# A change to a kernel

A Trainium2 kernel in raw Bass. Each change is traced through the code before it is run; then its result is given, and at the end why.

## The inputs

From the reference program:

~~~python
kernel_name = 'mk_decoder_preln_d1_seqx_r4_b5a06d'
~~~

The reference program's inputs, by name, type and shape:

~~~text
x: float32 [8, 256, 512]
ctx_1024: float32 [8, 256, 256]
fside_BxSx2_0: float32 [8, 256, 2]
L0_attn_wqkv: float32 [1536, 512]
L0_attn_wg: float32 [512, 512]
L0_attn_wo: float32 [512, 512]
L0_attn_gn_weight: float32 [8]
L0_attn_gn_bias: float32 [8]
L0_xattn_Wq: float32 [512, 512]
L0_xattn_Wkv: float32 [256, 1024]
L0_xattn_Wout: float32 [512, 512]
L0_xattn_bout: float32 [512]
L0_ffn_gate_w: float32 [8, 512]
L0_ffn_expert_fc1: float32 [8, 352, 512]
L0_ffn_expert_fc2: float32 [8, 352, 512]
L0_ffn_expert_proj: float32 [8, 512, 352]
L0_ffn_shared_fc1: float32 [1408, 512]
L0_ffn_shared_fc2: float32 [1408, 512]
L0_ffn_shared_proj: float32 [512, 1408]
L0_ffn_shared_gate_w: float32 [1, 512]
~~~

## The kernel

This version passes the check below. Parts that the changes do not touch are left out, as marked.

~~~python
from contextlib import ExitStack
import concourse.bass as bass
import numpy as np
from concourse import mybir
FP32 = mybir.dt.float32
FP32R = mybir.dt.float32r
FP16 = mybir.dt.float16
BF16 = mybir.dt.bfloat16
ALU = mybir.AluOpType
ACT = mybir.ActivationFunctionType
AX = mybir.AxisListType
P = 128
B, S, C = 8, 256, 512
NT = B * S // P
TB = S // P
KT = C // P
EPS = 1e-5
RH, RD, ROT = 8, 64, 32
XH, XD, CTXW = 32, 16, 256
# ... lines 20 to 25 left out
def matmul3(nc, out, left, right, start, stop):
    (lh, ll), (rh, rl) = left, right
    nc.tensor.matmul(out, ll, rh, start=start, stop=False)
    nc.tensor.matmul(out, lh, rl, start=False, stop=False)
    return nc.tensor.matmul(out, lh, rh, start=False, stop=stop)
class Chain:
    def __init__(self, engine, sem, per=0, turn=0, base=0):
        self.engine, self.sem, self.per, self.turn, self.base, self.n = engine, sem, per, turn, base, 0
    def step(self, instruction):
        instruction.then_inc(self.sem, 1)
        self.n += 1
        self.engine.wait_ge(self.sem, self.turn * self.per + (self.base + self.n))
def retention(nc, X, x_dram, wa_dram, decay_dram, rot_dram, gn_dram, blk_dram, ident, ident_dram):
    with ExitStack() as mem:
        def sb(name, shape, dt=FP32):
            return mem.enter_context(nc.sbuf_tensor("a_" + name, shape, dt))
# ... lines 42 to 44 left out
        qT, kT = sb("qT", [P, KT, S]), sb("kT", [P, KT, S])
        wh, wl = sb("wh", [P, 5, 2048], FP32R), sb("wl", [P, 5, 2048], FP32R)
        decay = sb("decay", [P, RH, 384])
        rot = sb("rot", [P, TB, 2, 2, ROT])
        gn = sb("gn", [P, 2, KT])
        blk = sb("blk", [P, P])
# ... lines 51 to 53 left out
        two, power = sb("two", [P, 1]), sb("power", [P, 1])
        xh, xl = sb("xh", [P, KT, S], FP32R), sb("xl", [P, KT, S], FP32R)
        qk = sb("qk", [P, 2, TB, C])
        t1, t2 = (xn[:, t, 0:RH * ROT].rearrange("p (h d) -> p h d", h=RH) for t in range(TB))
        vraw = sb("vraw", [P, TB, C])
        graw = sb("graw", [P, KT, S])
        u = sb("u", [P, KT, S])
        gcn = sb("gcn", [P, 2, KT, S])
        gc, n = gcn[:, 0, :, :], gcn[:, 1, :, :]
        zh, zl = sb("zh", [P, KT, S], FP32R), sb("zl", [P, KT, S], FP32R)
        sd = sb("sd", [P, 2, 2, 384])
        gst, gmv = sb("gst", [P, KT, 6]), sb("gmv", [P, KT, 2])
        gsq, gm = sb("gsq", [P, KT, 1]), sb("gm", [P, KT, 2])
# ... lines 67 to 69 left out
        def pb(name, shape):
            return mem.enter_context(nc.psum_tensor("a_" + name, shape, FP32))
        tp = pb("tp", [P, KT, S])
        gemm = pb("gemm", [P, 2, C])
        sc = pb("sc", [P, 2, 512])
        rt = pb("rt", [P, KT, S])
# ... lines 76 to 84 left out
        gemm_done, gemm_act = sem("gemm_done"), sem("gemm_act")
        rot_done, rot_added = sem("rot_done"), sem("rot_added")
        tq_done, tk_done, q_done, k_done = sem("tq_done"), sem("tk_done"), sem("q_done"), sem("k_done")
        sc_done, sd_done = sem("sc_done"), sem("sd_done")
        ret_done, tm_done = sem("ret_done"), sem("tm_done")
        gc_done, u_done, n_done, d_done, mish_done = (sem(k) for k in ("gc_done", "u_done", "n_done", "d_done", "mish_done"))
        gst_done, gmm_done, gmm_read, coef_done = sem("gst_done"), sem("gmm_done"), sem("gmm_read"), sem("coef_done")
        y_done, z_done, zh_done, zl_done = sem("y_done"), sem("z_done"), sem("zh_done"), sem("zl_done")
        wo_done, added = sem("wo_done"), sem("added")
# ... lines 94 to 96 left out
        def _(sp):
            sp.dma_start(X[:, 0:TB, :], x_dram[:, 0:TB, :]).then_inc(x0_in, 16)
            for k in range(NPIECE):
                if k >= 2:
                    sp.wait_ge(wl_done, k - 1)
                sp.dma_start(raw[:, k % 2, :], wa_dram[k, :, :]).then_inc(raw_in[k % 2], 16)
                if k == 1:
                    sp.dma_start(ident[:, :], ident_dram).then_inc(const_in, 16)
                    sp.dma_start(rot[:, :, :, :, :], rot_dram).then_inc(const_in, 16)
                    sp.dma_start(gn[:, :, :], gn_dram).then_inc(const_in, 16)
                    sp.dma_start(blk[:, :], blk_dram).then_inc(const_in, 16)
                    sp.dma_start(decay[:, :, :], decay_dram).then_inc(const_in, 16)
            sp.dma_start(X[:, TB:NT, :], x_dram[:, TB:NT, :]).then_inc(x_in, 16)
        @block.tensor
        def _(pe):
# ... lines 112 to 118 stand in the diff
                last.then_inc(tx_done, 1)
            def gemm_chunk(b, c, first, ks=range(KT)):
                if 0 in ks and (not first or c >= 2):
                    if first:
                        pe.wait_ge(gemm_act, c - 1)
                        pe.wait_ge(rot_done, min(c - 1, 4))
                    else:
                        pe.wait_ge(gemm_act, b * 8 + (c - 1 if c >= 2 else 0))
                        pe.wait_ge(rot_done, b * 4 + (min(c - 1, 4) if c >= 2 else 0))
                        if c < 2:
                            pe.wait_ge(added, b * 2 - 1)
                bank = gemm[:, c % 2, :]
                t, o = c % 2, (c // 2) * C
                for k in ks:
                    if first and c == 0:
                        pe.wait_ge(wl_done, k + 1)
                    last = matmul3(nc, bank, (xh[:, k, t * P:(t + 1) * P], xl[:, k, t * P:(t + 1) * P]),
# ... lines 136 to 143 stand in the diff
                for e in range(2):
                    r = slice(e * RD, (e + 1) * RD)
                    last = nc.tensor.matmul(sc[:, e, S:384], kT[r, p, P:S], qT[r, p, P:S], start=True, stop=True)
# ... lines 147 to 178 stand in the diff
                            pe.wait_ge(xl_done, b + 2)
                        gemm_chunk(b + 1, p, False, (0, 1))
                    if p + 1 < KT:
                        scores(b, p + 1)
                    if nxt:
                        gemm_chunk(b + 1, p, False, (2, 3))
# ... lines 185 to 230 stand in the diff
                nc.vector.tensor_copy(spare[:, :], st[:, 0, 0:1])
                for t in range(TB):
# ... lines 233 to 238 stand in the diff
                for t in range(TB):
                    last = nc.vector.tensor_scalar(xn[:, t, :], X[:, b * TB + t, :], mv[:, t, 0:1], rstd[:, t:t + 1],
                                                   ALU.subtract, ALU.mult)
                last.then_inc(xn_done, 1)
            def x_low(b):
                dve.wait_ge(xh_done, b + 1)
                nc.vector.tensor_tensor(xl[:, :, :], tp[:, :, :], as_f32(xh[:, :, :]), ALU.subtract).then_inc(xl_done, 1)
            def rotate(c, gb, first=False):
                dve.wait_ge(gemm_act, gb * 8 + c + 1)
                if not first or c:
                    dve.wait_ge(rot_added, gb * 4 + c)
                t, which = c % 2, c // 2
                src = gemm[:, c % 2, :].rearrange("p (h d) -> p h d", h=RH)
                cos = rot[:, t, which, 0, :].rearrange("p (o d) -> p o d", o=1).to_broadcast([P, RH, ROT])
                sin = rot[:, t, which, 1, :].rearrange("p (o d) -> p o d", o=1).to_broadcast([P, RH, ROT])
                H = ROT // 2
                nc.vector.tensor_tensor(t1[:, :, :], src[:, :, 0:ROT], cos, ALU.mult)
                nc.vector.tensor_tensor(t2[:, :, 0:H], src[:, :, H:ROT], sin[:, :, 0:H], ALU.mult)
# ... lines 257 to 289 stand in the diff
                own.step(last)
                own.step(nc.vector.tensor_tensor(gsq[:, :, :], gmv[:, :, 0:1], gmv[:, :, 0:1], ALU.mult))
                nc.vector.tensor_copy(gm[:, :, 0:1], gmv[:, :, 0:1])
                nc.vector.tensor_tensor(gm[:, :, 1:2], gmv[:, :, 1:2], gsq[:, :, :], ALU.add).then_inc(gst_done, 1)
# ... lines 294 to 300 stand in the diff
                nc.vector.tensor_scalar(gvar[:, :], gvar[:, :], EPS, None, ALU.add).then_inc(gvar_done, 1)
                dve.wait_ge(gpow_done, b + 1)
# ... lines 303 to 318 stand in the diff
            nc.vector.memset(gm[:, :, :], 0.0).then_inc(added, 1)
            own = Chain(dve, dve_own)
            dve.wait_ge(x0_in, 16)
            def first_norm(b):
                for t in range(TB):
                    tile = X[:, b * TB + t, :]
                    own.step(nc.vector.bn_stats(out=st[:, t, :], in_=tile))
                nc.vector.tensor_copy(spare[:, :], st[:, 0, 0:1])
                for t in range(TB):
                    last = nc.vector.bn_aggr(out=mv[:, t, :], in_=st[:, t, :])
                own.step(last)
                nc.vector.tensor_scalar(var[:, :], mv[:, :, 1], EPS, None, ALU.add).then_inc(var_done, 1)
                dve.wait_ge(rstd_done, b + 1)
                if b:
                    dve.wait_ge(tx_done, b)
                    dve.wait_ge(rot_added, b * 4)
                for t in range(TB):
                    last = nc.vector.tensor_scalar(xn[:, t, :], X[:, b * TB + t, :], mv[:, t, 0:1], rstd[:, t:t + 1],
                                                   ALU.subtract, ALU.mult)
                last.then_inc(xn_done, 1)
            first_norm(0)
            for k in range(NPIECE):
                dve.wait_ge(wh_done, k + 1)
                nc.vector.tensor_tensor(wl[:, k, :], raw[:, k % 2, :], as_f32(wh[:, k, :]), ALU.subtract).then_inc(wl_done, 1)
                if k == 1:
                    x_low(0)
                if k == 3:
                    dve.wait_ge(const_in, 80)
                    for c in range(2):
                        rotate(c, 0, True)
            for c in range(2, 4):
                rotate(c, 0, True)
# ... lines 351 to 361 stand in the diff
                act.wait_ge(gemm_done, gb * 8 + c + 1)
                bank = gemm[:, c % 2, :]
                if c < 4:
                    src = bank.rearrange("p (h d) -> p h d", h=RH)[:, :, ROT:RD]
                    dst = qk[:, c // 2, c % 2, :].rearrange("p (h d) -> p h d", h=RH)[:, :, ROT:RD]
                    nc.scalar.copy(dst, src).then_inc(gemm_act, 1)
                elif c < 6:
                    nc.scalar.copy(vraw[:, c - 4, :], bank).then_inc(gemm_act, 1)
# ... lines 370 to 380 stand in the diff
                    nc.scalar.copy(xh[:, :, :], tp[:, :, :]).then_inc(xh_done, 1)
                act.wait_ge(gc_done, b + 1)
# ... lines 383 to 403 stand in the diff
                if k == 1:
                    act.wait_ge(tx_done, 1)
                    nc.scalar.copy(xh[:, :, :], tp[:, :, :]).then_inc(xh_done, 1)
                if k == 3:
                    chunk_out(0, 0)
                    chunk_out(1, 0)
# ... lines 410 to 416 stand in the diff
            body(B - 1, False)
        @block.gpsimd
        def _(pool):
            def flat(a):
                return a[:, :, :].rearrange("p m s -> p (m s)")
            def root(b):
                pool.wait_ge(var_done, b + 1)
                nc.gpsimd.tensor_tensor(rstd[:, :], var[:, :], power[:, :].to_broadcast([P, TB]), ALU.pow).then_inc(rstd_done, 1)
            def rotated(c, gb):
                pool.wait_ge(rot_done, gb * 4 + c + 1)
# ... lines 427 to 446 stand in the diff
            pool.sem_inc(zl_done, 1)
            pool.sem_inc(ret_done, 2)
            pool.sem_inc(y_done, 1)
            root(0)
            for c in range(4):
                rotated(c, 0)
            root(1)
            with pool.Fori(0, B - 2) as b:
                body(b, True, True)
            body(B - 2, True, False)
            body(B - 1, False, False)
def cross_attention(nc, X, wb_dram, ctx_dram, pos_dram, freq_dram, bout_dram, ident):
    VW = 3 * XD + 1
    TWO_PI = 2.0 * np.pi
    with ExitStack() as mem:
        def sb(name, shape, dt=FP32):
            return mem.enter_context(nc.sbuf_tensor("b_" + name, shape, dt))
        def sem(name):
            return nc.alloc_semaphore("b_" + name)
        wh, wl = sb("wh", [P, 3, 2048], FP32R), sb("wl", [P, 3, 2048], FP32R)
        qs = sb("qs", [P, 2, TB, XH * 64])
        with nc.sbuf_tensor("b_raw", [P, 3, 2048], FP32) as whole:
            raw = [whole[:, k, :] for k in range(3)]
        qT, kT = sb("qT", [P, XH // 2, S], FP32R), sb("kT", [P, XH // 2, S], FP32R)
        xn = sb("xn", [P, TB, C])
        xh, xl = sb("xh", [P, KT, S], FP32R), sb("xl", [P, KT, S], FP32R)
        craw = sb("craw", [P, CKT, S])
        ch, cl = sb("ch", [P, CKT, S], FP32R), sb("cl", [P, CKT, S], FP32R)
        pf = sb("pf", [P, 2, TB * S])
        ph, pl = sb("ph", [P, 4, TB * S], FP16), sb("pl", [P, 4, TB * S], FP16)
# ... lines 477 to 488 left out
        mT = sb("mT", [32, 2, S], FP32R)
        rs, os = sb("rs", [P, TB * 4]), sb("os", [P, TB * 4, XD])
        def pb(name, shape):
            return mem.enter_context(nc.psum_tensor("b_" + name, shape, FP32))
        rt = pb("rt", [P, 4, 512])
        av = pb("av", [P, 2, 512])
        gm = pb("gm", [P, 2, 512])
# ... lines 496 to 514 left out
        for f, step in enumerate((-5, -3, 4, 12)):
# ... lines 516 to 519 left out
        def uses(g, what, n):
# ... lines 521 to 523 left out
            for m, use in enumerate(ORDER):
                if m % 2 == place % 2:
                    more = ahead - use[0] // T + (m <= place)
                    if isinstance(g, int):
                        total += min(max(g + more, 0), B)
# ... lines 529 to 547 left out
        def _(sp):
# ... lines 549 to 555 left out
            def body(b, nxt):
                if nxt:
                    sp.wait_ge(cl_done, b + 1)
                    sp.dma_start(craw[:, :, :], ctx_dram[b + 1, :, :, :]).then_inc(ctx_in, 16)
                for k in range(4):
                    sp.wait_ge(gm_read[BANK["m", k]], uses(b, "m", k))
                    for c in range(2):
                        for e in range(2):
                            row = 64 * e + 48 + c
                            sp.dma_start(as_f32(qT[row:row + 1, 4 * k:4 * k + 4, :]),
                                         as_f32(mT[8 * c + e:8 * c + e + 7:2, k % 2, :])).then_inc(m_moved[k % 2], 16)
# ... lines 567 to 571 left out
        def _(pe):
# ... lines 573 to 658 left out
            def body(b, live):
                for i in range(T):
                    for d, h in heads(i, live, 0):
                        rows(b + d, h)
                    for d, h in heads(i, live, LAGS):
                        logits(b + d, h)
                    for d, h in heads(i, live, LAGV):
                        values(b + d, h)
                    for step, what, n in ORDER:
                        for d in due(i, live, step):
                            use(b + d, what, n)
            bodies(pe, body)
        @block.vector
        def _(dve):
            def statistics(g):
                for t in range(TB):
                    last = nc.vector.bn_stats(out=st[:, t, :], in_=X[:, g * TB + t, :])
                last.then_inc(bn_done, 1)
                dve.wait_ge(bn_done, g * 2 + 1)
                nc.vector.tensor_copy(spare[:, :], st[:, 0, 0:1])
                for t in range(TB):
                    last = nc.vector.bn_aggr(out=mv[:, t, :], in_=st[:, t, :])
                last.then_inc(bn_done, 1)
                dve.wait_ge(bn_done, g * 2 + 2)
                nc.vector.tensor_scalar(var[:, :], mv[:, :, 1], EPS, None, ALU.add).then_inc(var_done, 1)
            def normalize(g):
                dve.wait_ge(rstd_done, g + 1)
                for t in range(TB):
                    last = nc.vector.tensor_scalar(xn[:, t, :], X[:, g * TB + t, :],
                                                   mv[:, t, 0:1], rstd[:, t:t + 1], ALU.subtract, ALU.mult)
                last.then_inc(xn_done, 1)
            def take(g, what, n):
# ... lines 691 to 714 left out
                elif what == "w":
                    dve.wait_ge(gm_mm[bank], uses(g, what, n))
                    tile = X[:, g * TB + n, :]
                    nc.vector.tensor_tensor(tile, src, tile, ALU.add).then_inc(gm_read[bank], 1)
                    dve.wait_ge(gm_read[bank], uses(g, what, n))
                    nc.vector.tensor_tensor(tile, tile, bout[:, :], ALU.add)
            def maximum(g, h):
                dve.wait_ge(row_mm, g * XH + (h + 1))
                nc.vector.tensor_reduce(out=mx[:, :, h], in_=rt[:, h % 2, :].rearrange("p (t s) -> p t s", s=S),
                                        op=ALU.max, axis=AX.X).then_inc(mx_done, 1)
            def negate(g, k):
# ... lines 726 to 732 left out
                nc.vector.tensor_scalar(nm[:, :, 0:8].bitcast(FP32R), part, -1.0, None, ALU.mult).then_inc(nmh_done, 1)
                dve.wait_ge(nmh_done, g * 4 + (k + 1))
                nc.vector.scalar_tensor_tensor(out=nm[:, :, 8:16], in0=part, scalar=-1.0, in1=nm[:, :, 0:8],
                                               op0=ALU.mult, op1=ALU.subtract).then_inc(nm_done, 1)
# ... lines 737 to 740 left out
            def group(g, q):
# ... lines 742 to 746 left out
                nc.vector.reciprocal(rs[:, :], src[:, :, 3 * XD]).then_inc(rs_done, 1)
                dve.wait_ge(rs_done, g * 8 + (q + 1))
                dst = attn[:, :, 64 * q:64 * q + 64].rearrange("p t (h d) -> p t h d", h=4)
                nc.vector.tensor_tensor(dst, os[:, :, :].rearrange("p (t h) d -> p t h d", t=TB),
                                        rs[:, :].rearrange("p (t h o) -> p t h o", t=TB, o=1).to_broadcast([P, TB, 4, XD]),
                                        ALU.mult).then_inc(attn_done, 1)
            def body(b, live):
                for i in range(T):
                    if isinstance(b, int) and b < 0 and i in (8, 9, 10):
                        low_weights(i - 8)
                    if isinstance(b, int) and b < 0 and i == 11:
                        angles()
                    for d in due(i, live, NORM):
                        statistics(b + d)
                    for d in due(i, live, NORM + 3):
                        normalize(b + d)
                    for step, what, n in ORDER:
                        for d in due(i, live, step + 1):
                            take(b + d, what, n)
                    for d, h in heads(i, live, 0):
                        maximum(b + d, h)
                    for k in range(4):
                        for d in due(i, live, 8 * k + 8):
                            negate(b + d, k)
                    for d, h in heads(i, live, LAGS):
                        high_exp(b + d, h)
                    for q in range(8):
                        for d in due(i, live, LAGV + 4 * q + 4):
                            group(b + d, q)
# ... lines 776 to 790 left out
            def low_weights(k):
                dve.wait_ge(wh_done, k + 1)
                nc.vector.tensor_tensor(wl[:, k, :], raw[k], as_f32(wh[:, k, :]), ALU.subtract).then_inc(wl_done, 1)
# ... lines 794 to 796 left out
        def _(act):
            def take(g, what, n):
# ... lines 799 to 803 left out
                if what == "x":
# ... lines 805 to 807 left out
                    nc.scalar.copy(xh[:, :, a], src.rearrange("p (m s) -> p m s", s=P)).then_inc(xh_done, 1)
                elif what == "o":
# ... lines 810 to 812 left out
                    nc.scalar.copy(ah[:, :, a], src.rearrange("p (m s) -> p m s", s=P)).then_inc(ah_done, 1)
                elif what == "v":
                    if not (fresh(g)):
                        act.wait_ge(vpart, g * 6)
                    nc.scalar.copy(vn[:, n * XH:(n + 1) * XH, :].rearrange("p h d -> p (h d)"), src).then_inc(gm_read[bank], 1)
                elif what == "m":
                    if not (fresh(g) and n < 2):
                        act.wait_ge(m_moved[n % 2], g * 128 + n // 2 * 64)
                    nc.scalar.copy(mT[:, n % 2, :], src[0:32, 0:S]).then_inc(gm_read[bank], 1)
# ... lines 822 to 827 left out
            def high_context(g):
                act.wait_ge(ctx_in, g * 16 + 16)
                nc.scalar.copy(ch[:, :, :], craw[:, :, :]).then_inc(ch_done, 1)
# ... lines 831 to 844 left out
            def v_part(g, half, k):
                if k == 0:
                    if not fresh(g):
                        act.wait_ge(av_done, g * XH + (16 * half - 12))
# ... lines 849 to 851 left out
                else:
                    act.wait_ge(vrest, g * 4 + (2 * half + k))
                nc.scalar.copy(of_half(v3, half)[:, :, :, k * XD:(k + 1) * XD], of_half(vn, half)).then_inc(vpart, 1)
# ... lines 855 to 859 left out
            def body(b, live):
                for i in range(T):
                    if isinstance(b, int) and b < 0 and i in (6, 8, 9):
                        k = (6, 8, 9).index(i)
                        act.wait_ge(raw_in[k], 16)
                        nc.scalar.copy(wh[:, k, :], raw[k]).then_inc(wh_done, 1)
                    if isinstance(b, int) and b < 0 and i == 12:
                        act.wait_ge(ang_done, 1)
                        nc.scalar.activation(cs[:, :, :], ang[:, :, :], ACT.Sin).then_inc(cs_done, 1)
                    for step, what, n in ORDER:
                        for d in due(i, live, step + 1):
                            take(b + d, what, n)
                    for d in due(i, live, CONTEXT):
                        high_context(b + d)
                    for (half, k), step in VPART.items():
                        for d in due(i, live, step):
                            v_part(b + d, half, k)
                    for n, step in ROWS.items():
                        for d in due(i, live, step + 2):
                            high_rows(b + d, n)
                    for d, h in heads(i, live, LAGS):
                        exponentials(b + d, h)
# ... lines 882 to 884 left out
        def _(pool):
            def root(g):
                pool.wait_ge(var_done, g + 1)
                nc.gpsimd.tensor_tensor(rstd[:, :], var[:, :], power[:, :].to_broadcast([P, TB]), ALU.pow).then_inc(rstd_done, 1)
# ... lines 889 to 891 left out
            def sum_rows(g, n):
# ... lines 893 to 896 left out
                nc.gpsimd.tensor_tensor(rr[:, :, 8:16], bs[:, 0, :, :], ac[:, 1, :, :], ALU.add).then_inc(summed, 1)
# ... lines 898 to 903 left out
            def v_rest(g, half, k):
                pool.wait_ge(vpart, g * 6 + (3 * half + k + 1))
                v = of_half(vn, half)
                nc.gpsimd.tensor_tensor(v, v, of_half(v3, half)[:, :, :, k * XD:(k + 1) * XD], ALU.subtract).then_inc(vrest, 1)
# ... lines 908 to 910 left out
            def body(b, live):
                for i in range(T):
                    if isinstance(b, int) and b < 0 and i == 8:
                        clear_rows()
                    for d in due(i, live, NORM + 1):
                        root(b + d)
                    for d in due(i, live, CONTEXT + 1):
                        low_context(b + d)
                    for n, step in ROWS.items():
                        for d in due(i, live, step + 2):
                            low_rows(b + d, n)
                        for d in due(i, live, step + 1):
                            sum_rows(b + d, n)
                    for (half, k), step in VPART.items():
                        if k < 2:
                            for d in due(i, live, step + 1):
                                v_rest(b + d, half, k)
                    for d, h in heads(i, live, LAGS):
                        low_exp(b + d, h)
# ... lines 930 to 945 left out
def feed_forward(nc, X, wc_dram, sel_dram, gate_dram, key_dram, ident, out_dram):
    G = NT // 4
    PW = 3 * C
    with ExitStack() as mem:
        def sb(name, shape, dt=FP32):
            return mem.enter_context(nc.sbuf_tensor("c_" + name, shape, dt))
        def pb(name, shape, stack):
            return stack.enter_context(nc.psum_tensor("c_" + name, shape, FP32))
# ... lines 954 to 957 left out
        wh, wl = sb("wh", [P, 4, PW], FP32R), sb("wl", [P, 4, PW], FP32R)
        sel = sb("sel", [32, 4, P], FP32R)
        cT = sb("cT", [32, NT * P], FP32R)
        with nc.sbuf_tensor("c_xn", [P, 4, C], FP32) as xn:
            pass
        with nc.sbuf_tensor("c_cc", [P, NT, P], FP32) as cc:
# ... lines 964 to 978 left out
        with ExitStack() as early:
            tp = pb("tp", [P, 4, C], early)
            rl, rt = pb("rl", [P, C], early), pb("rt", [P, 4, P], early)
# ... lines 982 to 996 left out
        ymm_done, added = sem("ymm_done"), sem("added")
# ... lines 998 to 1002 left out
        def _(sp):
            def piece(f, slot, used):
# ... lines 1005 to 1016 left out
            for g in range(G):
                sp.wait_ge(added, (CH * G + g) * 4 + 5)
                sp.dma_start(out_dram[:, 4 * g:4 * g + 4, :], X[:, 4 * g:4 * g + 4, :]).then_inc(out_done, 16)
            sp.wait_ge(out_done, 16 * G)
        @block.gpsimd
        def _(pool):
# ... lines 1023 to 1036 left out
            for g in range(G):
                pool.wait_ge(var_done, g + 1)
                nc.gpsimd.tensor_tensor(rstd[:, :], var[:, :], power[:, :].to_broadcast([P, 4]), ALU.pow).then_inc(rstd_done, 1)
# ... lines 1040 to 1047 left out
        def _(dve):
# ... lines 1049 to 1051 left out
            dve.sem_inc(added, 1)
            dve.sem_inc(ymm_done, 8)
            def statistics(g):
                for k in range(4):
                    last = nc.vector.bn_stats(out=st[:, k, :], in_=X[:, g * 4 + k, :])
                own.step(last)
                nc.vector.tensor_copy(spare[:, :], st[:, 0, 0:1])
                for k in range(4):
                    last = nc.vector.bn_aggr(out=mv[:, k, :], in_=st[:, k, :])
                own.step(last)
                nc.vector.tensor_scalar(var[:, :], mv[:, :, 1], EPS, None, ALU.add).then_inc(var_done, 1)
            def normalize(g):
                dve.wait_ge(rstd_done, g + 1)
                for k in range(4):
                    if g:
                        dve.wait_ge(tx_done, g * 4 + (k - 3))
                    nc.vector.tensor_scalar(xn[:, k, :], X[:, g * 4 + k, :], mv[:, k, 0:1], rstd[:, k:k + 1],
                                            ALU.subtract, ALU.mult).then_inc(xn_done, 1)
# ... lines 1070 to 1075 left out
            def router_logits(g):
                dve.wait_ge(rt_done, g + 1)
                nc.vector.tensor_copy(L[:, 4 * g:4 * g + 4, :], rt[:, :, 0:16]).then_inc(L_done, 1)
# ... lines 1079 to 1128 left out
            def hidden(n, par):
                dve.wait_ge(s_done, n + 1)
                nc.vector.tensor_tensor(t[:, :], s[:, par, :], fc[:, par, 1, :], ALU.mult).then_inc(t_done, 1)
                dve.wait_ge(t_done, n + 2)
                nc.vector.tensor_tensor(hf[:, par, :], t[:, :], gate[:, :], ALU.mult).then_inc(hf_done, 1)
# ... lines 1134 to 1136 left out
            def add(q, g, k):
                dve.wait_ge(ymm_done, q * 4 + (k + 9))
                tile = X[:, 4 * g + k, :]
                nc.vector.tensor_tensor(tile, tile, yp[:, k % 3, :], ALU.add).then_inc(added, 1)
# ... lines 1141 to 1162 left out
        def _(act):
            act.wait_ge(const_in, 32)
            nc.scalar.copy(gwh[:, :, :], graw[:, :, :]).then_inc(gwh_done, 1)
            def high_x(g):
                for k in range(4):
                    act.wait_ge(tx_done, g * 4 + (k + 1))
                    at = slice((g * 4 + k) * P, (g * 4 + k + 1) * P)
                    nc.scalar.copy(xh[:, :, at], tp[:, k, :].rearrange("p (m s) -> p m s", s=P)).then_inc(xh_done, 1)
# ... lines 1171 to 1204 left out
        def _(pe):
            def transpose_x(g):
                for k in range(4):
                    pe.wait_ge(xn_done, g * 4 + (k + 1))
                    pe.wait_ge(xl_done, g * 4 + (k + 1))
                    for m in range(KT):
                        last = nc.tensor.transpose(tp[:, k, m * P:(m + 1) * P], xn[:, k, m * P:(m + 1) * P], ident[:, :])
                    last.then_inc(tx_done, 1)
# ... lines 1213 to 1275 left out
            with pe.Fori(0, TURNS) as it:
                for qq in range(2 * G):
# ... lines 1278 to 1280 left out
                    nxt = (qq + 1) // G
# ... lines 1282 to 1288 left out
def retention_tables():
# ... lines 1290 to 1292 left out
    decay = np.where(near[:, None, :] >= 0, gamma[None, :, None] ** np.maximum(near, 0)[:, None, :], 0.0)
# ... lines 1294 to 1296 left out
    base = (np.arange(0, ROT, 2) + 0.4 * ROT) / (1.4 * ROT)
# ... lines 1298 to 1305 left out
def layout_retention(i):
# ... lines 1307 to 1310 left out
    decay, rot = retention_tables()
    gn = np.stack([np.repeat(i[k], RD).reshape(KT, P).T for k in ("L0_attn_gn_weight", "L0_attn_gn_bias")], 1)
    blk = np.kron(np.eye(P // RD), np.full((RD, RD), 1.0 / RD)).astype(np.float32)
# ... lines 1314 to 1338 left out
def decoder_layer(nc, ins, out_dram):
    with ExitStack() as mem:
        X = mem.enter_context(nc.sbuf_tensor("residual", [P, NT, C], FP32))
        ident = mem.enter_context(nc.sbuf_tensor("identity", [P, P], FP32))
# ... lines 1343 to 1360 left out
~~~

## The check

Each version is built for the chip and then run in the instruction-level simulator with its race detector on. The run must end, and the outputs must be finite and agree with the reference within bounds. A version can fail by a data race, a semaphore race, a deadlock, NaN or inf, wrong values, a read of memory that it has not written, or a refusal by the build. The simulator fills memory that was never written with NaN and refuses most reads of bytes that still belong to an earlier tile. The race detector takes semaphore waits and drains, with what follows from them, as order. Queue order serves between TensorE's matmuls and transposes, except in the row-tile case below; on another engine it does not order a compute instruction's write after an earlier compute instruction's read, whatever the distance. It also counts as data races, when nothing orders them, two engines on one PSUM bank and 32-partition quadrant, reads included; two matmuls from different row tiles of one tiling mode into one bank and quadrant; and two Pool instructions in which different Q7 cores both read or both write the same 16 partitions, the cores being counted from each operand's start partition. A wait on an engine's compute instruction covers its earlier compute instructions. Most reads of SBUF or PSUM bytes last written under another tensor's name are refused, padding included.

## Change 1, to the kernel above

~~~diff
--- before.py
+++ after.py
@@ -112,7 +112,7 @@
             def transpose_x(b, first):
                 pe.wait_ge(xn_done, b + 1)
                 if not first:
-                    pe.wait_ge(q_done, b)
+                    pe.wait_ge(k_done, b)
                 for t in range(TB):
                     for k in range(KT):
                         last = nc.tensor.transpose(tp[:, k, t * P:(t + 1) * P], xn[:, t, k * P:(k + 1) * P], ident[:, :])
@@ -136,8 +136,13 @@
                                    (wh[:, k, o:o + C], wl[:, k, o:o + C]), k == 0, k == KT - 1)
                 if KT - 1 in ks:
                     last.then_inc(gemm_done, 1)
-            def scores(b, p):
+            def scores(b, p, first=False):
                 pe.wait_ge(sd_done, b * 4 + p + 1)
+                if p == 0:
+                    pe.wait_ge(q_done, b + 1)
+                    pe.wait_ge(k_done, b + 1)
+                    if not first:
+                        pe.wait_ge(z_done, b)
                 for e in range(2):
                     r = slice(e * RD, (e + 1) * RD)
                     nc.tensor.matmul(sc[:, e, 0:S], kT[r, p, 0:P], qT[r, p, :], start=True, stop=True)
@@ -147,32 +152,45 @@
                 last.then_inc(sc_done, 1)
             def ret(b, p):
                 pe.wait_ge(sd_done, b * 4 + p + 2)
+                if p == 0:
+                    pe.wait_ge(y_done, b + 1)
                 for j, at, cols in ((0, slice(0, S), slice(0, S)), (1, slice(P, S), slice(S, 384))):
                     for e in range(2):
                         h = 2 * p + e
                         last = nc.tensor.matmul(rt[e * RD:(e + 1) * RD, p, at], vraw[:, j, h * RD:(h + 1) * RD],
                                                 sd[:, p % 2, e, cols], start=j == 0, stop=j == 1)
                 last.then_inc(ret_done, 1)
-            def transpose_qk(b):
-                pe.wait_ge(rot_added, b * 4 + 4)
-                pe.wait_ge(gemm_act, b * 8 + 8)
+            def transpose_q(b):
+                pe.wait_ge(rot_added, b * 4 + 2)
+                pe.wait_ge(gemm_act, b * 8 + 2)
                 pe.wait_ge(xl_done, b + 1)
-                pe.wait_ge(gmm_read, b + 1)
                 for t in range(TB):
                     for k in range(KT):
                         last = nc.tensor.transpose(tp[:, k, t * P:(t + 1) * P], qk[:, 0, t, k * P:(k + 1) * P], ident[:, :])
                 last.then_inc(tq_done, 1)
-                pe.wait_ge(y_done, b + 1)
+            def transpose_k(b):
+                pe.wait_ge(rot_added, b * 4 + 4)
+                pe.wait_ge(gemm_act, b * 8 + 4)
+                pe.wait_ge(q_done, b + 1)
                 for t in range(TB):
                     for k in range(KT):
-                        last = nc.tensor.transpose(rt[:, k, t * P:(t + 1) * P], qk[:, 1, t, k * P:(k + 1) * P], ident[:, :])
+                        last = nc.tensor.transpose(tp[:, k, t * P:(t + 1) * P], qk[:, 1, t, k * P:(k + 1) * P], ident[:, :])
                 last.then_inc(tk_done, 1)
-            def body(b, nxt):
-                if nxt:
-                    transpose_x(b + 1, False)
-                pe.wait_ge(q_done, b + 1)
-                pe.wait_ge(k_done, b + 1)
-                scores(b, 0)
+            def output(b, alone):
+                pe.wait_ge(zh_done, b + 1)
+                pe.wait_ge(zl_done, b + 2)
+                for t in range(TB):
+                    if alone:
+                        pe.wait_ge(added, b * 2 + 1)
+                    else:
+                        pe.wait_ge(gemm_act, b * 8 + 15 + t)
+                    for k in range(KT):
+                        last = matmul3(nc, gemm[:, t, :], (zh[:, k, t * P:(t + 1) * P], zl[:, k, t * P:(t + 1) * P]),
+                                       (wh[:, 4, k * C:(k + 1) * C], wl[:, 4, k * C:(k + 1) * C]), k == 0, k == KT - 1)
+                    last.then_inc(wo_done, 1)
+            def body(b, lead, nxt, after):
+                if lead:
+                    output(b - 1, False)
                 for p in range(KT):
                     if nxt:
                         if p == 0:
@@ -185,46 +203,44 @@
                     ret(b, p)
                 if nxt:
                     gemm_chunk(b + 1, 4, False)
+                pe.wait_ge(gst_done, b + 1)
+                nc.tensor.matmul(sc[:, 0, 0:2 * KT], blk[:, :], gm[:, :, :], start=True, stop=True).then_inc(gmm_done, 1)
+                if nxt:
+                    transpose_q(b + 1)
                     gemm_chunk(b + 1, 5, False)
-                pe.wait_ge(gst_done, b + 1)
-                nc.tensor.matmul(tp[:, 0, 0:2 * KT], blk[:, :], gm[:, :, :], start=True, stop=True).then_inc(gmm_done, 1)
-                if nxt:
+                    transpose_k(b + 1)
                     gemm_chunk(b + 1, 6, False)
                 pe.wait_ge(mish_done, b + 1)
-                pe.wait_ge(sd_done, b * 4 + 5)
+                pe.wait_ge(gmm_read, b + 2)
                 for t in range(TB):
                     for k in range(KT):
                         last = nc.tensor.transpose(sc[:, k // 2, k % 2 * S + t * P:k % 2 * S + (t + 1) * P],
                                                    mish[:, 2 * t + k // 2, k % 2 * P:(k % 2 + 1) * P], ident[:, :])
                 last.then_inc(tm_done, 1)
+                if after:
+                    transpose_x(b + 2, False)
                 if nxt:
                     gemm_chunk(b + 1, 7, False)
-                    transpose_qk(b + 1)
-                pe.wait_ge(zh_done, b + 1)
-                pe.wait_ge(zl_done, b + 2)
-                for t in range(TB):
-                    if nxt:
-                        pe.wait_ge(gemm_act, b * 8 + 15 + t)
-                    else:
-                        pe.wait_ge(added, b * 2 + 1)
-                    for k in range(KT):
-                        last = matmul3(nc, gemm[:, t, :], (zh[:, k, t * P:(t + 1) * P], zl[:, k, t * P:(t + 1) * P]),
-                                       (wh[:, 4, k * C:(k + 1) * C], wl[:, 4, k * C:(k + 1) * C]), k == 0, k == KT - 1)
-                    last.then_inc(wo_done, 1)
+                    scores(b + 1, 0)
             pe.wait_ge(const_in, 80)
             transpose_x(0, True)
             pe.wait_ge(xl_done, 1)
             for c in range(8):
                 gemm_chunk(0, c, True)
             pe.wait_ge(wl_done, NPIECE)
-            transpose_qk(0)
-            with pe.Fori(0, B - 2) as b:
-                body(b, True)
-            body(B - 2, True)
-            body(B - 1, False)
+            transpose_q(0)
+            transpose_k(0)
+            transpose_x(1, False)
+            scores(0, 0, True)
+            body(0, False, True, True)
+            with pe.Fori(1, B - 2) as b:
+                body(b, True, True, True)
+            body(B - 2, True, True, False)
+            body(B - 1, True, False, False)
+            output(B - 1, True)
         @block.vector
         def _(dve):
-            def layernorm(own, b):
+            def statistics(own, b):
                 for t in range(TB):
                     tile = X[:, b * TB + t, :]
                     own.step(nc.vector.bn_stats(out=st[:, t, :], in_=tile))
@@ -233,6 +249,7 @@
                     last = nc.vector.bn_aggr(out=mv[:, t, :], in_=st[:, t, :])
                 own.step(last)
                 nc.vector.tensor_scalar(var[:, :], mv[:, :, 1], EPS, None, ALU.add).then_inc(var_done, 1)
+            def normalize(b):
                 dve.wait_ge(rstd_done, b + 1)
                 dve.wait_ge(tx_done, b)
                 dve.wait_ge(rot_added, b * 4)
@@ -257,33 +274,58 @@
                 nc.vector.tensor_tensor(t2[:, :, H:ROT], src[:, :, 0:H], sin[:, :, H:ROT], ALU.mult)\
                     .then_inc(rot_done, 1)
             OWN_PROLOGUE, OWN = 3, 12
-            def body(b, nxt, norm, base):
+            def decayed(b, p):
+                dve.wait_ge(sc_done, b * 4 + p + 1)
+                dve.wait_ge(ret_done, b * 4 + p + 1)
+                nc.vector.tensor_tensor(sd[:, p % 2, :, :], sc[:, :, 0:384], decay[:, 2 * p:2 * p + 2, :], ALU.mult)\
+                    .then_inc(sd_done, 1)
+            def reciprocals(pieces):
+                for piece in pieces:
+                    half = d[:, piece // 2, piece % 2 * P:(piece % 2 + 1) * P]
+                    last = nc.vector.reciprocal(half, half)
+                return last
+            def group_stats(b, p):
+                dve.wait_ge(ret_done, b * 4 + p + 3)
+                return nc.vector.bn_stats(out=gst[:, p, :], in_=rt[:, p, :])
+            def add_output(b):
+                for t in range(TB):
+                    dve.wait_ge(wo_done, b * 2 + t + 1)
+                    tile = X[:, b * TB + t, :]
+                    nc.vector.tensor_tensor(tile, tile, gemm[:, t, :], ALU.add).then_inc(added, 1)
+            def body(b, lead, nxt, norm, base):
                 own = Chain(dve, dve_own, 0 if isinstance(b, int) else OWN, b, base)
+                if nxt:
+                    x_low(b + 1)
+                decayed(b, 0)
                 dve.wait_ge(gemm_act, b * 8 + 8)
                 nc.vector.tensor_scalar(gc[:, :, :], graw[:, :, :], 20.0, None, ALU.min).then_inc(gc_done, 1)
+                if lead:
+                    add_output(b - 1)
+                decayed(b, 1)
+                dve.wait_ge(u_done, b + 1)
+                nc.vector.scalar_tensor_tensor(out=n[:, :, :], in0=u[:, :, :], scalar=2.0, in1=u[:, :, :],
+                                               op0=ALU.add, op1=ALU.mult).then_inc(n_done, 1)
                 if nxt:
-                    x_low(b + 1)
-                for p in range(KT):
-                    dve.wait_ge(sc_done, b * 4 + p + 1)
-                    dve.wait_ge(ret_done, b * 4 + p + 1)
-                    nc.vector.tensor_tensor(sd[:, p % 2, :, :], sc[:, :, 0:384], decay[:, 2 * p:2 * p + 2, :], ALU.mult)\
-                        .then_inc(sd_done, 1)
-                    if nxt:
-                        rotate(p, b + 1)
-                    if p == 0:
-                        dve.wait_ge(u_done, b + 1)
-                        nc.vector.scalar_tensor_tensor(out=n[:, :, :], in0=u[:, :, :], scalar=2.0, in1=u[:, :, :],
-                                                       op0=ALU.add, op1=ALU.mult).then_inc(n_done, 1)
-                    if p == 1:
-                        dve.wait_ge(d_done, b + 1)
-                    for piece in {1: (0, 1), 2: (2, 3, 4), 3: (5, 6, 7)}.get(p, ()):
-                        half = d[:, piece // 2, piece % 2 * P:(piece % 2 + 1) * P]
-                        last = nc.vector.reciprocal(half, half)
-                own.step(last)
-                dve.wait_ge(ret_done, b * 4 + 6)
-                for m in range(KT):
-                    last = nc.vector.bn_stats(out=gst[:, m, :], in_=rt[:, m, :])
-                own.step(last)
+                    rotate(0, b + 1)
+                decayed(b, 2)
+                group_stats(b, 0)
+                dve.wait_ge(d_done, b + 1)
+                reciprocals((0, 1))
+                if nxt:
+                    rotate(1, b + 1)
+                if norm:
+                    statistics(own, b + 2)
+                decayed(b, 3)
+                reciprocals((2, 3))
+                group_stats(b, 1)
+                if nxt:
+                    rotate(2, b + 1)
+                reciprocals((4, 5))
+                group_stats(b, 2)
+                own.step(reciprocals((6, 7)))
+                if nxt:
+                    rotate(3, b + 1)
+                own.step(group_stats(b, 3))
                 nc.vector.tensor_copy(spare[:, :], gst[:, 0, 0:1])
                 for m in range(KT):
                     last = nc.vector.bn_aggr(out=gmv[:, m, :], in_=gst[:, m, :])
@@ -294,7 +336,7 @@
                 own.step(nc.vector.tensor_tensor(n[:, :, :], n[:, :, :], d[:, :, :], ALU.mult))
                 nc.vector.tensor_tensor(mish[:, :, :], n[:, :, :], graw[:, :, :], ALU.mult).then_inc(mish_done, 1)
                 dve.wait_ge(gmm_done, b + 1)
-                nc.vector.tensor_copy(gmv[:, :, :], tp[:, 0, 0:2 * KT].rearrange("p (m s) -> p m s", s=2)).then_inc(gmm_read, 1)
+                nc.vector.tensor_copy(gmv[:, :, :], sc[:, 0, 0:2 * KT].rearrange("p (m s) -> p m s", s=2)).then_inc(gmm_read, 1)
                 dve.wait_ge(gmm_read, b + 2)
                 own.step(nc.vector.tensor_tensor(gsq[:, :, :], gmv[:, :, 0:1], gmv[:, :, 0:1], ALU.mult))
                 own.step(nc.vector.tensor_tensor(gvar[:, :], gmv[:, :, 1], gsq[:, :, 0], ALU.subtract))
@@ -303,16 +345,12 @@
                 own.step(nc.vector.tensor_tensor(ga[:, :], gvar[:, :], gn[:, 0, :], ALU.mult))
                 own.step(nc.vector.tensor_tensor(gvar[:, :], gmv[:, :, 0], ga[:, :], ALU.mult))
                 nc.vector.tensor_tensor(gb[:, :], gn[:, 1, :], gvar[:, :], ALU.subtract).then_inc(coef_done, 1)
+                if norm:
+                    normalize(b + 2)
                 dve.wait_ge(y_done, b + 2)
                 dve.wait_ge(tm_done, b + 1)
                 nc.vector.tensor_tensor(z[:, :, :], y[:, :, :], sc[:, :, :].rearrange("p a (b s) -> p (a b) s", s=S), ALU.mult)\
                     .then_inc(z_done, 1)
-                if norm:
-                    layernorm(own, b + 2)
-                for t in range(TB):
-                    dve.wait_ge(wo_done, b * 2 + t + 1)
-                    tile = X[:, b * TB + t, :]
-                    nc.vector.tensor_tensor(tile, tile, gemm[:, t, :], ALU.add).then_inc(added, 1)
                 return base + own.n
             nc.vector.memset(gst[:, :, :], 0.0).then_inc(sd_done, 1)
             nc.vector.memset(gmv[:, :, :], 0.0).then_inc(gmm_read, 1)
@@ -351,11 +389,13 @@
             dve.wait_ge(x_in, 16)
             first_norm(1)
             assert own.n == OWN_PROLOGUE * 2
-            with dve.Fori(0, B - 2) as b:
-                steps = body(b, True, True, OWN_PROLOGUE * 2)
+            steps = body(0, False, True, True, OWN_PROLOGUE * 2)
             assert steps == OWN_PROLOGUE * 2 + OWN, steps - OWN_PROLOGUE * 2
-            steps = body(B - 2, True, False, OWN_PROLOGUE * 2 + (B - 2) * OWN)
-            body(B - 1, False, False, steps)
+            with dve.Fori(1, B - 2) as b:
+                body(b, True, True, True, OWN_PROLOGUE * 2)
+            steps = body(B - 2, True, True, False, OWN_PROLOGUE * 2 + (B - 2) * OWN)
+            body(B - 1, True, False, False, steps)
+            add_output(B - 1)
         @block.scalar
         def _(act):
             def chunk_out(c, gb):
@@ -370,11 +410,12 @@
                 else:
                     g = 2 * (c - 6)
                     nc.scalar.copy(graw[:, g:g + 2, :].rearrange("p m s -> p (m s)"), bank).then_inc(gemm_act, 1)
-            def qk_out(b):
+            def q_out(b):
                 act.wait_ge(tq_done, b + 1)
                 nc.scalar.copy(qT[:, :, :], tp[:, :, :]).then_inc(q_done, 1)
+            def k_out(b):
                 act.wait_ge(tk_done, b + 1)
-                nc.scalar.copy(kT[:, :, :], rt[:, :, :]).then_inc(k_done, 1)
+                nc.scalar.copy(kT[:, :, :], tp[:, :, :]).then_inc(k_done, 1)
             def body(b, nxt):
                 if nxt:
                     act.wait_ge(tx_done, b + 2)
@@ -383,21 +424,23 @@
                 act.wait_ge(zl_done, b + 1)
                 nc.scalar.activation(u[:, :, :], gc[:, :, :], ACT.Exp).then_inc(u_done, 1)
                 if nxt:
-                    for c in range(6):
+                    for c in range(5):
                         chunk_out(c, b + 1)
-                    act.wait_ge(mish_done, b + 1)
-                    chunk_out(6, b + 1)
+                    q_out(b + 1)
                 act.wait_ge(coef_done, b + 1)
                 for m in range(KT):
                     last = nc.scalar.activation(y[:, m, :], rt[:, m, :], ACT.Identity, bias=gb[:, m:m + 1], scale=ga[:, m:m + 1])
                 last.then_inc(y_done, 1)
                 if nxt:
-                    chunk_out(7, b + 1)
+                    chunk_out(5, b + 1)
+                    k_out(b + 1)
+                    act.wait_ge(mish_done, b + 1)
+                    chunk_out(6, b + 1)
                 act.wait_ge(z_done, b + 1)
                 act.wait_ge(added, b * 2 + 1)
                 nc.scalar.copy(zh[:, :, :], z[:, :, :]).then_inc(zh_done, 1)
                 if nxt:
-                    qk_out(b + 1)
+                    chunk_out(7, b + 1)
             for k in range(NPIECE):
                 act.wait_ge(raw_in[k % 2], 16 * (k // 2 + 1))
                 nc.scalar.copy(wh[:, k, :], raw[:, k % 2, :]).then_inc(wh_done, 1)
@@ -410,7 +453,8 @@
             for c in range(2, 8):
                 chunk_out(c, 0)
             act.wait_ge(wl_done, NPIECE)
-            qk_out(0)
+            q_out(0)
+            k_out(0)
             with act.Fori(0, B - 2) as b:
                 body(b, True)
             body(B - 2, True)
@@ -427,20 +471,21 @@
                 dst = qk[:, c // 2, c % 2, :].rearrange("p (h d) -> p h d", h=RH)[:, :, 0:ROT]
                 nc.gpsimd.tensor_tensor(dst, t1[:, :, :], t2[:, :, :], ALU.add).then_inc(rot_added, 1)
             def body(b, nxt, norm):
+                pool.wait_ge(n_done, b + 1)
+                nc.gpsimd.tensor_tensor(flat(d), flat(n), two[:, :].to_broadcast([P, KT * S]), ALU.add).then_inc(d_done, 1)
                 if nxt:
                     pool.wait_ge(tk_done, b + 1)
                     rotated(0, b + 1)
-                pool.wait_ge(n_done, b + 1)
-                nc.gpsimd.tensor_tensor(flat(d), flat(n), two[:, :].to_broadcast([P, KT * S]), ALU.add).then_inc(d_done, 1)
+                    rotated(1, b + 1)
+                if norm:
+                    root(b + 2)
                 if nxt:
-                    for c in range(1, 4):
-                        rotated(c, b + 1)
+                    rotated(2, b + 1)
+                    rotated(3, b + 1)
                 pool.wait_ge(gvar_done, b + 1)
                 nc.gpsimd.tensor_tensor(gvar[:, :], gvar[:, :], power[:, :].to_broadcast([P, KT]), ALU.pow).then_inc(gpow_done, 1)
                 pool.wait_ge(zh_done, b + 1)
                 nc.gpsimd.tensor_tensor(zl[:, :, :], z[:, :, :], as_f32(zh[:, :, :]), ALU.subtract).then_inc(zl_done, 1)
-                if norm:
-                    root(b + 2)
             for a, value in ((two, 2.0), (power, -0.5)):
                 nc.gpsimd.memset(a[:, :], value).then_inc(pads, 1)
             pool.wait_ge(pads, 2)
~~~

### Trace

1. Hunks, in order.
 - `transpose_x` waits `k_done` instead of `q_done` (`tp`).
 - `scores` gains `q_done`, `k_done` and `z_done` waits at p == 0 (`sc`, `qT`, `kT`).
 - `ret` gains a `y_done` wait at p == 0 (`rt`). `transpose_q` and `transpose_k` both use `tp`. `output` is split out (`gemm`, `zh`, `zl`).
 - The PE body puts output(b-1) first, moves the group matmul to `sc`, waits `gmm_read` before the `mish` transposes, issues `transpose_x(b+2)` inside, and ends with `scores(b+1, 0)`. Body 0 is peeled and `Fori(1, B - 2)` follows.
 - DVE: `layernorm` is split into `statistics` and `normalize`. `decayed`, `reciprocals`, `group_stats` and `add_output` are interleaved. `gmv` comes from `sc`.
 - ACT: `q_out` and `k_out` both read `tp`, and the chunks are reordered.
 - Pool: `d` comes before the rotations, and `root` sits between rotations 1 and 2.

2. `transpose_x`, `transpose_q` and `transpose_k` share `tp`. The cycle is x, q, k. transpose_q(b) waits `xl_done, b + 1`, so the DVE read has finished, and the ACT `xh` copy before it. transpose_k waits `q_done, b + 1`. transpose_x(b) waits `k_done, b`, the ACT copy for tile b-1. For b = 1 that is 1, met by k_out(0). `tp` closes.

3. `qT`, `kT`, `qk`. q_out(b+1) waits `tq_done` at b+2, which PE signals after scores(b,3), so the old reads have completed. ACT writes `qk` for b+1 after k_out(b), which waited `tk_done, b + 1`. Pool waits the same value before `rotated(0, b + 1)`. Closed.

4. `gemm` banks. output(b-1, False) waits `gemm_act, (b-1)*8 + 15 + t`, which is 8b+7 for bank 0 (chunk 6 of b read) and 8b+8 for bank 1 (chunk 7 read). The next writer, gemm_chunk(b+1, 0), waits `added` at 2(b+1)-1 = 2b+1. With the initial increment from the `gm` memset, add_output(0) through add_output(b-1) give 1+2b. For b = 0 the wait is 1 and the memset meets it. output(7, True) waits `added` 15, given by 1+14. Closed.

5. `zh`. ACT waits `added, b * 2 + 1` before overwriting `zh`. That counts the adds through b-1, so output(b-1) is finished. Those adds sit in DVE body b before z, and no cycle arises. `graw` chunk 6 still waits `mish_done, b + 1`. `vraw` chunk 4 waits a `gemm_done` that PE raises after ret(b,3). Closed.

6. Own counts. `statistics` has 2+1 = 3 steps. Then come reciprocals 1, group stats 1, aggregation 1, `gsq` 1, n*d 1, `gsq` 1, `gvar` 1, `ga` 1 and `gvar` 1, giving 12 = OWN. Body 0 starts at base 6. The loop at b = 1 waits 12+6+n, which matches. Body 6 starts at 6+72 = 78, also correct.

7. Is there a deadlock at the end of a body?
 - PE order is chunk 4, group matmul, q, chunk 5, k, chunk 6, `mish` transposes, x(b+2), chunk 7, scores(b+1,0).
 - ACT order is chunks 0 to 4, q, y, chunk 5, k, chunk 6, zh, chunk 7.
 - y needs `coef_done`. DVE needs `gmm_done` and `gpow_done` for it, and neither depends on chunk 5.
 - PE chunk 7 waits `gemm_act` 8(b+1)+6, met by chunk_out(5).
 - x(b+2) needs `normalize(b+2)`, which needs rotations of b+1 (`rot_added` 4(b+2)) and root(b+2). Root's `var_done` comes from `statistics`, after rotate(1), and Pool's rotated(0) and rotated(1) before it are already fed.
 - scores(b+1,0) needs z(b). z needs y and tm, both earlier. No cycle is visible.

8. DVE write after read across bodies: does body b overwrite anything z(b-1) reads without order? x_low(b+1) waits `xh_done`, and ACT reaches that copy only after waiting `z_done, b`. In the last body, decayed(b,0) waits scores(b,0), which waited `z_done, b`. This closes even if the left-out lines alias `y` with `gc`.

9. `sc`. The group matmul follows ret(b,3), which waited `sd_done` 4b+5, i.e. decayed(b,3). The `mish` transposes wait `gmm_read, b + 2`, after the copy. scores(b+1,0) waits `z_done, b + 1`. Closed by bank as well.

10. `rt`. `rt` is [P, 4, 256] FP32, 1024 bytes per index. Indices 0 and 1 fill one 2 KiB bank, 2 and 3 the other. The old `bn_stats` read `rt` only after `ret_done, b * 4 + 6`, all four `ret` calls. Now `group_stats(b, 0)` waits `dve.wait_ge(ret_done, b * 4 + p + 3)` = 4b+3. `ret_done` starts at 2 (`pool.sem_inc(ret_done, 2)`), so this is ret(b,0) alone. Is ret(b,1), which writes `rt[:, 1, ...]` in the same bank, ordered with it?

11. Follow b = 0.
 - PE at p = 0 issues scores(0,1), then ret(0,0), making `ret_done` 3.
 - At p = 1 it issues gemm chunk 1 half, scores(0,2) (`sc_done` 3), the other half, and ret(0,1), which waits only `sd_done` 3, i.e. decayed(0,1).
 - DVE runs decayed(0,1), n, rotate(0,1), decayed(0,2), then group_stats(0,0). Its strongest PE waits are `sc_done` 3 and `ret_done` 3, both signalled before ret(0,1).
 - rotate(0,1) waits `gemm_act` 9, chunk 0 only, issued earlier still.
 - In the other direction, ret(0,1) waits nothing later than decayed(0,1).

 So `bn_stats` of `rt[:, 0, :]` and the matmuls into `rt[:, 1, :]` are unordered, on one bank and over all four quadrants (e = 0 and e = 1 cover partitions 0-63 and 64-127). The Trainium skill's PSUM page says that a TensorE write and a VectorE read in the same bank × quadrant collide even at disjoint columns.

12. The other pieces. group_stats(b,1) waits 4b+4; ret(b,2) and ret(b,3) write the other bank, so it is safe. group_stats(b,2) waits 4b+5 while ret(b,3), released by decayed(b,3) (`sd_done` 4b+5), writes `rt[:, 3, ...]` in the same bank. rotate(2, b+1) waits chunk 2, which precedes ret(b,2), and Pool's rotated(1, b+1), which adds no later PE work. This pair is also unordered. group_stats(b,3) waits 4b+6 and is safe.

13. Weighing: counts, buffers and cross-engine cycles hold. The two unordered bank pairs in `rt` occur in every body. The first is group_stats(0,0) against ret(0,1), already in body 0. The forecast is a data race by PSUM bank conflict.

Verdict before the run: it fails with a data race (chance of passing: 4 in 100).

### Result

The version failed with a data race.

~~~text
PsumBankConflict: PSUM bank conflict (core 0): DVE READ(a_rt) and the earlier PE WRITE(a_rt) both use PSUM bank 6, partitions 0-31, and nothing orders them: the earlier instruction is PE instruction #171 and engine DVE is only synchronized with PE instructions through #162.
Prior Instruction I-282 :  PE Matmult out=[dt.float32@a_rt_set+384:[[1024, 64], [1, 128]]] in=[dt.float32@a_sd_set+1024:[[1536, 128], [1, 128]], dt.float32@a_vraw_set+640:[[1024, 128], [1, 64]]] start_tensor_calc=False stop_tensor_calc=True tile_size=(128, 64) tile_position=(0, 0) 
Current Instruction I-1136 : DVE BNStats wait:S[a_ret_done]>=3 out=[dt.float32@a_gst_set:[[24, 128], [1, 6]]] in=[dt.float32@a_rt_set:[[1024, 128], [1, 256]]] 
~~~

## Trying a fix

Steps 10 to 12 found this: the BNStats waiting `a_ret_done` >= 3 is `group_stats(0, 0)`, and PE #171, writing `a_rt` in bank 6, is in `ret(0, 1)`. A repair can make each read wait for both `ret` calls of its bank, the pair 2 and 3 included.

~~~diff
--- before.py
+++ after.py
@@ -286,5 +286,5 @@
                 return last
             def group_stats(b, p):
-                dve.wait_ge(ret_done, b * 4 + p + 3)
+                dve.wait_ge(ret_done, b * 4 + p // 2 * 2 + 4)
                 return nc.vector.bn_stats(out=gst[:, p, :], in_=rt[:, p, :])
             def add_output(b):
~~~

The waits become 4b+4 for p 0 and 1, and 4b+6 for p 2 and 3, so both writers of each `rt` bank have finished. The risk is a deadlock, but `ret(b, 1)` needs only `decayed(b, 1)`, and `ret(b, 3)` needs `decayed(b, 3)` and rotations 0 and 1, all earlier on the vector engine. Own counts do not change. A second fault behind left-out aliases of `y`, `z` or `mish` remains possible but less likely than a pass. Chance of passing: 84 in 100.

The patched version passed the check.

The pass confirms the cause and the patch as a whole; the raised wait of pair 2 and 3 was not tested alone, and the version was not run on a chip. It cures the fault and gives up the overlap of `group_stats(b, 0)` with `ret(b, 1)` and `group_stats(b, 2)` with `ret(b, 3)`. "needs only `decayed(b, 1)`" is false: ahead of it `gemm_chunk(b + 1, 1, False, (0, 1))` waits `added` at 2b+1, met by earlier adds.

## Why change 1 failed

Two engines may not use one PSUM bank and 32-partition quadrant without order, reads and disjoint columns included; the check and the Trainium skill's PSUM page both state this. Before the change, `dve.wait_ge(ret_done, b * 4 + 6)` stood ahead of every `bn_stats` of `rt` and covered all four `ret` calls. On a chip, an actual overlap raises `PSUM_COLLISION`, status 1004, and the reader mostly gets wrong data (not run).

The trace in hindsight. Steps 10 and 11 decided it, naming the exact pair. Step 12's second pair, `group_stats(b, 2)` at 4b+5 against `ret(b, 3)` released at `sd_done` 4b+5, recounts correctly; the failing run stopped before showing it, and in the patched version that read waits 4b+6. The pass also bears out steps 2 to 9 on `tp`, `gemm`, `sc`, the own count of 12 and deadlock, since the patch changes one wait value and no order of instructions. Step 8 allowed for an alias in left-out lines but rested on printed waits.

To carry over. When one wait for a whole PSUM tensor is split into a wait per slice, work out how many slices share a 2 KiB bank, and order each read, by a wait on one side or the other, with every matmul into that bank and the quadrants it reads, not only with those into its own columns.
